# A change to a kernel

A Trainium2 kernel in raw Bass. Each change is traced through the code before it is run; then its result is given, and at the end why.

## The inputs

From the reference program:

~~~python
kernel_name = 'mk_gps_d1_gnn_r8_d510b8'
~~~

The reference program's inputs, by name, type and shape:

~~~text
x: float32 [2500, 512]
src: int32 [42500]
dst: int32 [42500]
edge_type_8: int32 [42500]
L0_gnn_W_self: float32 [512, 512]
L0_gnn_b_self: float32 [512]
L0_gnn_W_rel: float32 [16, 512, 512]
L0_gnn_b_rel: float32 [16, 512]
L0_mix_qkv_w: float32 [1536, 512]
L0_mix_qkv_b: float32 [1536]
L0_mix_out_w: float32 [512, 512]
L0_mix_out_b: float32 [512]
L0_mix_ln_gamma: float32 [512]
L0_mix_ln_beta: float32 [512]
L0_ffn_Ins_tk: float32 [1, 16, 512]
L0_ffn_gate_w: float32 [512, 8]
L0_ffn_expert_w: float32 [8, 512, 512]
L0_ffn_expert_b: float32 [8, 512]
L0_ffn_gamma_w: float32 [8, 512]
L0_ffn_beta_w: float32 [8, 512, 512]
L0_ffn_rmod_w: float32 [512, 8]
~~~

## The kernel

This version passes the check below. Parts that the changes do not touch are left out, as marked.

~~~python
from contextlib import ExitStack
import concourse.bass as bass
from concourse import mybir
F32 = mybir.dt.float32
F32R = mybir.dt.float32r
I32 = mybir.dt.int32
ALU = mybir.AluOpType
ACT = mybir.ActivationFunctionType
AX = mybir.AxisListType
P = 128
N = 2500
NT = 20
NPAD = NT * P
D = 512
KC = D // P
R = 8
NREL = 2 * R
# ... lines 18 to 23 left out
GT = 2 * ST
IT = 44
SPI = ST // IT
# ... lines 27 to 32 stand in the diff
SR = 4
# ... lines 34 to 40 stand in the diff
        sems = {}
        def sem(name):
# ... lines 43 to 55 stand in the diff
        HS = sb("HS", [P, HB, D])
        Wraw = sb("Wraw", [P, 2, D])
        brd = sb("brd", [P, 2, D])
        tbl = sb("tbl", [P, GT, 2], I32)
        ident = sb("ident", [P, P])
        iotaf = sb("iotaf", [P, P])
        ltri = sb("ltri", [P, P])
        ones = sb("ones", [P, P])
# ... lines 64 to 70 left out
        rs = sb("rs", [P, NT])
# ... lines 72 to 76 left out
        nb = sb("nb", [P, NT])
# ... lines 78 to 83 left out
        stoff = sb("stoff", [1, ST], I32)
# ... lines 85 to 87 left out
        isum = sb("isum", [P, KC])
        rmg = sb("rmg", [P, KC, 3 * NX])
# ... lines 90 to 100 stand in the diff
        zb, zz, xmf, kt, vt, kE, kR, kb = (UM[:, i, :] for i in range(8))
        kvs = UM[:, 8, :].rearrange("p (k c) -> p k c", k=KC)
# ... lines 103 to 107 left out
        qT = UM[:, 15, :]
        bb = HS[:, 3, :]
# ... lines 110 to 116 stand in the diff
        eI = UM[:, 12:14, :].rearrange("p a b -> p (a b)").bitcast(I32)[:, 0:3 * EC].rearrange("p (a b) -> p a b", a=3)
        pay = msg[:, 0:2 * MC].rearrange("p (t c) -> p t c", c=2)
        adr = msg[:, 2 * MC:3 * MC]
        even = [G[:, 2 * u, :] for u in range(4)]
        odd = [G[:, 2 * u + 1, :] for u in range(4)] + [HS[:, u, :] for u in range(3)] + [UM[:, 14, :]]
        loc = tbl[:, :, :].bitcast(F32)
# ... lines 123 to 141 left out
        def xt(T, k, i):
            return T[:, k * NPAD + i * P:k * NPAD + (i + 1) * P]
        def xt3(T, i):
            return T[:, :].rearrange("p (k n) -> p k n", k=KC)[:, :, i * P:(i + 1) * P]
        def mw(T, q, k):
            return T[:, (q * KC + k) * D:(q * KC + k + 1) * D]
        def mx(T, s, k):
            o = 4 * KC * D + s * D + k * P
            return T[:, o:o + P]
# ... lines 151 to 163 stand in the diff
        wsrc = w_all.rearrange("m (k p) n -> (m k) p n", p=P)
        class Chain:
            def __init__(self, eng, name):
                self.eng, self.sem, self.n, self.base = eng, sem(name), 0, 0
            def __call__(self, ins):
                ins.then_inc(self.sem, 1)
                self.n += 1
                self.eng.wait_ge(self.sem, self.base + self.n)
# ... lines 172 to 178 left out
        def load_w(sp, q, k):
            sp.wait_ge(S("w_lo"), 4 * q + k + 1)
            row = wsrc[4 * q + k] if isinstance(q, int) else wsrc[bass.ds(4 * q + k, 1)].rearrange("a p n -> (a p) n")
            sp.dma_start(Wraw[:, k % 2, :], row).then_inc(S(f"w_raw{k % 2}"), 16)
        def hi_w(act, q, k, dst):
            act.wait_ge(S(f"w_raw{k % 2}"), 16 * (2 * q + k // 2 + 1))
            act.activation(dst, Wraw[:, k % 2, :], ACT.Copy).then_inc(S("w_hi"), 1)
        def lo_w(dve, q, k, dst, hi):
            dve.wait_ge(S("w_hi"), 4 * q + k + 1)
            dve.tensor_tensor(dst, Wraw[:, k % 2, :], hi.bitcast(F32), ALU.subtract).then_inc(S("w_lo"), 1)
        block = ctx.enter_context(nc.Block())
        @block.sync
        def _(sp):
# ... lines 192 to 201 left out
            sp.dma_start(acc[0:N - (NT - 1) * P, (NT - 1) * D:NT * D], x[(NT - 1) * P:N, :]).then_inc(S("x_in3"), 16)
            for k in range(2):
                load_w(sp, 0, k)
            sp.dma_start(brd[:, 0, :], b_all[0:1, :].to_broadcast([P, D])).then_inc(S("b_in0"), 16)
# ... lines 206 to 211 stand in the diff
                sp.dma_start(ap[:], v).then_inc(S("c_in"), 16)
            for j, v in enumerate((gate, rmod, gamw)):
                sp.dma_start(rmg[:, :, j * NX:(j + 1) * NX], v).then_inc(S("c_in"), 16)
            for g in range(4):
                sp.wait_ge(S("xn_ok"), g + 1)
                sp.dma_start(xn_d[5 * g * P:(5 * g + 5) * P, :].rearrange("(i p) d -> p i d", p=P),
                             acc[:, 5 * g * D:(5 * g + 5) * D].rearrange("p (i d) -> p i d", d=D)).then_inc(S("xn_out"), 16)
            def h_matrix(m, par, more=None):
                for k in range(2):
                    load_w(sp, m + 1, k)
                sp.wait_ge(S("h_ev"), CE + 20 * m)
                sp.dma_start(brd[:, 1 - par, :], b_all[bass.ds(m + 1, 1), :].to_broadcast([P, D])).then_inc(S(f"b_in{1 - par}"), 16)
                for i in range(NT):
                    sp.wait_ge(S("h_ev"), CE + 20 * m + i + 1)
                    sp.dma_start(h_d[bass.ds((m * NT + i) * P, P), :], HS[:, i % HB, :]).then_inc(S(f"h_out{i % HB}"), 16)
# ... lines 227 to 230 left out
            def load_x(i):
                rows = min(P, N - i * P)
                sp.dma_start(G[0:rows, i % 4, :], x[i * P:i * P + rows, :]).then_inc(S(f"xr{i % 4}"), 16)
# ... lines 234 to 260 left out
            def step(it, M=None, A=None, L=None, B=None, C=None, Q=None, U=None, O=None, V=None, Y=None):
# ... lines 262 to 272 left out
                if isinstance(it, int) and it == 22:
                    sp.wait_ge(S("m_k2"), NT)
                    sp.dma_start(brd[:, 0, :], b_all[WQ:WQ + 1, :].to_broadcast([P, D])).then_inc(S("mb_in"), 16)
# ... lines 276 to 281 left out
            def load_y(Y):
                sp.dma_start(yb, z_d[bass.ds(Y * P, P), :]).then_inc(S("y_in"), 16)
            def out_tile(Y):
                sp.wait_ge(S("m_y"), C1 + Y + 1)
                sp.dma_start(z_d[bass.ds(Y * P, P), :], yo).then_inc(S("z_out"), 16)
            schedule(sp, step)
            out_tile(NT - 2)
            load_y(NT - 1)
# ... lines 290 to 314 stand in the diff
        def _(pool):
            ch = Chain(pool, "pool_ch")
            def waited():
                pool.sem_inc(S("pool_waited"), 1)
            pool.memset(eI[:, 0:2, ECOL:EC], NPAD - 1).then_inc(S("e_dummy"), 2)
            pool.memset(eI[:, 2:3, ECOL:EC], 0).then_inc(S("e_dummy"), 1)
            pool.wait_ge(S("e_dummy"), 3)
            pool.memset(acc[64:P, (NT - 1) * D:NT * D], 0.0).then_inc(S("x_pad"), 1)
            pool.wait_ge(S("x_pad"), 1)
            ch(pool.memset(ltri[:], 1.0))
            pool.affine_select(out=ltri[:], in_=ltri[:], compare_op=ALU.is_gt, fill=0.0, base=0,
                               pattern=[[1, P]], channel_multiplier=-1)
            pool.memset(ones[:], 1.0).then_inc(S("k_cst"), 1)
            ch(pool.memset(ident[:], 0.0))
            pool.affine_select(out=ident[:], in_=ident[:], compare_op=ALU.not_equal, fill=1.0, base=0,
                               pattern=[[-1, P]], channel_multiplier=1).then_inc(S("k_id"), 1)
# ... lines 331 to 333 left out
            pool.iota(iotaf[:], pattern=[[1, P]], base=0, channel_multiplier=0,
                      allow_small_or_imprecise_dtypes=True).then_inc(S("k_iota"), 1)
            pool.iota(spf[0:1, 0:ST], pattern=[[1, ST]], base=0, channel_multiplier=0,
                      allow_small_or_imprecise_dtypes=True).then_inc(S("k_iota"), 1)
            pool.memset(mhalf[:], -0.5)
# ... lines 339 to 350 stand in the diff
            pool.wait_ge(S("adr"), 1)
            pool.wait_ge(S("t_init"), 16)
            def scatter(j):
                for h in range(2):
                    c = (2 * j + h) * SCH
                    if not isinstance(j, int):
# ... lines 357 to 362 left out
                    for u in range(SCH):
                        pool.indirect_dma_start(
                            out=tab_d, out_offset=bass.IndirectOffsetOnAxis(ap=scr_i[:, h, u:u + 1], axis=0),
                            in_=scr_v[:, h, u, :], in_offset=None).then_inc(S(f"sc{h}"), 16)
# ... lines 367 to 377 left out
            def gathers(it):
                for h in range(2):
                    if not isinstance(it, int):
                        for s in range(4 * h, 4 * h + 4):
                            pool.wait_ge(S(f"g_odd{s}"), 16 * it)
                            pool.wait_ge(S(f"g_even{s % 4}"), 16 * (2 * it + h - 1))
                        waited()
                    ch(pool.tensor_copy(idxr[:, h, :], tbl[:, bass.ds(16 * it + 8 * h, 8), 0]))
                    for u in range(8):
# ... lines 387 to 389 left out
                        pool.indirect_dma_start(
                            out=odd[s] if u % 2 else even[s % 4], out_offset=None, in_=h_d,
                            in_offset=bass.IndirectOffsetOnAxis(ap=idxr[:, h, u:u + 1], axis=0)
                        ).then_inc(S(f"g_odd{s}" if u % 2 else f"g_even{s % 4}"), 16)
            gathers(0)
            with pool.Fori(1, IT) as it:
                ch.enter(it - 1, 2)
                gathers(it)
                ch.leave(IT - 1)
# ... lines 399 to 404 stand in the diff
            def w_half(q, par, ks=range(KC)):
                for k in ks:
                    hi_w(act, q, k, Wh[:, par, k, :])
            for i in range(NT):
                act.wait_ge(S("t_pe"), i + 1)
                act.activation(xt3(xTh, i), psb[4 + i % 2][:].rearrange("p (k c) -> p k c", k=KC), ACT.Copy).then_inc(S("t_hi"), 1)
                if i in (4, 8, 12, 16):
                    w_half(0, 0, [i // 4 - 1])
            with act.Fori(0, NREL // 2) as j:
                for par in range(2):
                    act.wait_ge(S("h_pe"), C1 + NT * (2 * j + par))
                    w_half(2 * j + par + 1, 1 - par)
            def st_step(it, s):
                st = SPI * it + s
                act.wait_ge(S(f"g_even{s % 4}"), 16 * (2 * it + s // 4 + 1))
                act.wait_ge(S("st_pe"), CP - SR + st + 1)
                act.activation(cut(sph, xTh, s), even[s % 4], ACT.Copy).then_inc(S("st_hi"), 1)
            def z_part(A, tile):
                act.wait_ge(S("z_in"), 16 * (A + 1))
                act.wait_ge(S("m_tr"), C1 + A)
                act.activation(zz, zb, ACT.Identity, bias=nb2[:, bass.ds(tile, 1)],
                               scale=rs2[:, bass.ds(tile, 1)]).then_inc(S("m_z"), 1)
            def xm_part(A, last, n):
                act.wait_ge(S("m_tr"), C1 + A + 1)
                act.wait_ge(S("m_lo"), C1 + A)
                for k in range(KC):
                    xa = act.activation(xmf[:, k * P:(k + 1) * P], psb[4][:, k * P:(k + 1) * P], ACT.Identity,
                                        bias=bcol[:, k:k + 1], scale=gcol[:, k:k + 1])
# ... lines 433 to 436 left out
            def step(it, M=None, A=None, L=None, B=None, C=None, Q=None, U=None, O=None, V=None, Y=None):
                if not isinstance(it, int) and A is not None:
                    ch.enter(it - (LOOP2 if Q is not None else LOOP1), 1)
                for s in range(SPI):
# ... lines 441 to 446 left out
                    if s == 6 and B is not None:
                        act.wait_ge(S("m_k2"), B + 1)
                        act.activation(kE, kb, ACT.Exp, bias=vbias[:, bass.ds(B, 1)])
                        act.activation(kR, kb, ACT.Relu, bias=vbias[:, bass.ds(B, 1)]).then_inc(S("m_e"), 1)
                    if s == 6 and Q is not None:
                        act.wait_ge(S("m_k2"), NT + Q + 1)
                        act.activation(kE, kb, ACT.Exp)
                        act.activation(kR, kb, ACT.Relu).then_inc(S("m_e"), 1)
                    if s == 7 and A is not None:
                        if second(it, Q):
                            xm_part(A, "m_k", C1 + A) if Q is not None else xm_part(A, "m_p1", C1 + NT)
                        else:
# ... lines 459 to 465 stand in the diff
                        act.wait_ge(S("m_kv"), C1 + B)
                        act.activation(vt, psb[3][:], ACT.Copy).then_inc(S("m_v"), 1)
                    st_step(it, s)
                if not isinstance(it, int) and A is not None:
                    ch.leave(41 - LOOP2 if Q is not None else 21 - LOOP1)
            def o_hi(O):
                act.wait_ge(S("o_tr"), O + 1)
                act.wait_ge(S("o_p"), C1 + O)
                act.activation(mxs(xTh, 1), psb[7][:], ACT.Copy).then_inc(S("o_hi"), 1)
# ... lines 475 to 478 left out
            schedule(act, step)
            o_hi(NT - 1)
# ... lines 481 to 507 stand in the diff
                for k in range(KC):
                    a = pe.matmul(ps, lh(k), rh(k), start=(first and k == 0), stop=False)
                    a = pe.matmul(ps, lh(k), rl(k), start=False, stop=False)
                    a = pe.matmul(ps, ll(k), rh(k), start=False, stop=(last and k == KC - 1))
                return a
# ... lines 513 to 515 left out
            pe.matmul(psb[7][:, 32:32 + NT], ones[:], cnt[:], start=True, stop=True).then_inc(S("pre"), 1)
            pe.wait_ge(S("k_id"), 1)
            for i in range(NT):
                if i % 5 == 0:
                    pe.wait_ge(S("xn_ok"), i // 5 + 1)
                if i >= 2:
                    pe.wait_ge(S("t_lo"), i - 1)
# ... lines 523 to 525 left out
            pe.wait_ge(S("t_lo"), NT)
# ... lines 527 to 557 left out
            def step(it, M=None, A=None, L=None, B=None, C=None, Q=None, U=None, O=None, V=None, Y=None):
                for s in range(SPI):
# ... lines 560 to 600 left out
                    if s == 7 and O is not None:
                        if U is not None:
                            pe.wait_ge(S("q_t"), U + 1)
# ... lines 604 to 606 left out
                    if s == 7 and U is not None:
                        pe.wait_ge(S("kvs_ok"), 1)
                        pe.wait_ge(S("q_t"), U + 1)
                        if O is not None:
                            pe.wait_ge(S("o_n"), O + 1)
                        for k in range(KC):
                            c = slice(k * P, (k + 1) * P)
                            pe.matmul(psb[5][:, c], qT[:, c], kvs[:, k, :], start=(k == 0), stop=(k == KC - 1), skip_group_check=True)
                            a = pe.matmul(psb[6][:, 2 * k:2 * k + 2], qT[:, c], ks2[:, k, :], start=(k == 0), stop=(k == KC - 1), skip_group_check=True)
                        a.then_inc(S("o_pe"), 1)
                    st_step(it, s)
# ... lines 618 to 625 stand in the diff
            for k in range(KC):
                a = pe.matmul(psb[3][0:NX, 0:2], rmg[:, k, 2 * NX:3 * NX], isb[:, k, 0:2], start=(k == 0), stop=(k == KC - 1))
            a.then_inc(S("rg_pe"), 1)
            schedule(pe, step)
            o_proj(NT - 1)
# ... lines 631 to 691 stand in the diff
            dve.sem_inc(S("w_lo"), 2)
            dve.sem_inc(S("st_ev"), 2)
            dve.sem_inc(S("st_lo"), 4)
            dve.sem_inc(S("bw_used"), 2)
            dve.sem_inc(S("st_pe"), CP)
            dve.wait_ge(S("e_in"), 96)
            T = eI[:, 0:2, :].rearrange("p a b -> p (a b)")
            ti = tmp.bitcast(I32)
# ... lines 700 to 702 left out
            for b in range(NT):
                dve.tensor_scalar(msk, bk, float(b), None, ALU.is_equal, ALU.add, accum_out=cnt[:, b:b + 1]).then_inc(S("cnt"), 1)
# ... lines 705 to 736 left out
            def sort_ops():
# ... lines 738 to 742 left out
                si, mi = scn.bitcast(I32), msk.bitcast(I32)
# ... lines 744 to 769 left out
            def h_matrix(j, par, nxt=True, between=None, more=None):
                m = 2 * j + par
                dve.wait_ge(S(f"b_in{par}"), 16 * (j + 1))
                for i in range(NT):
# ... lines 774 to 779 left out
                    if nxt:
                        dve.wait_ge(S(f"h_out{i % HB}"), 16 * (5 * m + i // HB))
                    dst = HS[:, i % HB, :] if nxt else at(i)
                    dve.tensor_tensor(dst, psb[i % HB][:], brd[:, par, :], ALU.add).then_inc(S("h_ev"), 1)
# ... lines 784 to 794 left out
            with dve.Fori(2, NREL // 2) as mj:
                h_matrix(mj, 0)
# ... lines 797 to 804 stand in the diff
                              isum[:].unsqueeze(1).unsqueeze(3).to_broadcast([P, NX, KC, NX]), ALU.mult)
            for k in range(KC):
                a = dve.tensor_scalar(isb[:, k, :], ones[:], isum[:, k:k + 1], None, ALU.mult)
            a.then_inc(S("ib_ok"), 1)
            ch(dve.tensor_copy(gth[:], rmg[:, :, 0:NX]))
            dve.tensor_tensor(gtl[:], rmg[:, :, 0:NX], gth[:].bitcast(F32), ALU.subtract)
            dve.wait_ge(S("rs2"), 1)
            dve.scalar_tensor_tensor(nb2[:], mv2[:, :, 0], -1.0, rs2[:], ALU.mult, ALU.mult).then_inc(S("nb2"), 1)
# ... lines 813 to 815 left out
            def st_step(it, s):
# ... lines 817 to 821 left out
                dve.tensor_tensor(cut(spl, xTl, s), even[s % 4], cut(sph, xTh, s).bitcast(F32),
                                  ALU.subtract).then_inc(S("st_lo"), 1)
            def st_add(st, b):
                col = dve.value_load(stoff[0:1, bass.ds(st, 1)], min_val=0, max_val=(NT - 1) * D)
# ... lines 826 to 908 left out
            for st in (ST - 2, ST - 1):
                st_add(st, st % 2)
# ... lines 911 to 921 stand in the diff
                    dve.scalar_tensor_tensor(at(i), at(i), 0.0, HS[:, i % 3, :], ALU.max, ALU.add).then_inc(S("f_x1"), 1)
                    if i > 4 * g:
                        dve.wait_ge(S("f_x1"), i)
                        dve.bn_stats(stn[:, i - 1 - 4 * g, :], at(i - 1))
                dve.wait_ge(S("f_x1"), 4 * g + 4)
                ch(dve.bn_stats(stn[:, 3, :], at(4 * g + 3)))
                for i in range(4 * g, 4 * g + 4):
                    a = dve.bn_aggr(mv[:, i, :], stn[:, i - 4 * g, :])
                ch(a)
                q = slice(4 * g, 4 * g + 4)
                dve.tensor_scalar(ve[:, q], mv[:, q, 1], EPS, None, ALU.add).then_inc(S("f_ve"), 1)
            def nb_part(g):
                q = slice(4 * g, 4 * g + 4)
                dve.wait_ge(S("f_rs"), g + 1)
# ... lines 936 to 1010 stand in the diff
    import numpy as np
# ... lines 1012 to 1030 left out
    aps = [nc.dram_tensor(f"in_{k}", v.shape, mybir.dt.from_np(v.dtype), kind="ExternalInput").ap() for k, v in ins.items()]
    out = nc.dram_tensor("out_0", (N, D), F32, kind="ExternalOutput").ap()
    h_d = nc.dram_tensor("h_scratch", (NREL * NPAD, D), F32, kind="Internal").ap()
# ... lines 1034 to 1039 stand in the diff
~~~

## The check

Each version is built for the chip and then run in the instruction-level simulator with its race detector on. The run must end, and the outputs must be finite and agree with the reference within bounds. A version can fail by a data race, a semaphore race, a deadlock, NaN or inf, wrong values, a read of memory that it has not written, or a refusal by the build. The simulator fills memory that was never written with NaN and refuses most reads of bytes that still belong to an earlier tile.

## Change 1, to the kernel above

~~~diff
--- before.py
+++ after.py
@@ -27,6 +27,7 @@
 SCH = 9
 NX = 8
 NI = 16
+NSL = (2 * NPAD - NX) // P + NX
 EPS = 1e-5
 EPSN = 1e-8
 HB = 4
@@ -34,7 +35,7 @@
 assert SPI * IT == ST and MC % (2 * SCH) == 0
 SELF, WQ, WK, WV, WO, WX = 16, 17, 18, 19, 20, 21
 def build(nc, x, src, dst, et, w_all, b_all, gam_col, bet_col, insT, gate, rmod, gamw, betw, out,
-          h_d, xn_d, z_d, tab_d):
+          h_d, xn_d, z_d, tab_d, tok_d):
     with ExitStack() as ctx:
         def sb(name, shape, dt=F32):
             return ctx.enter_context(nc.sbuf_tensor(name, shape, dt))
@@ -43,13 +44,15 @@
             if name not in sems:
                 sems[name] = ctx.enter_context(nc.semaphore(name))
             return sems[name]
+        with nc.sbuf_tensor("We", [P, NX * KC, 2, D], F32R) as We:
+            pass
         xTh = sb("xTh", [P, KC * NPAD], F32R)
         xTl = sb("xTl", [P, KC * NPAD], F32R)
-        acc = sb("acc", [P, NT * D])
         with nc.sbuf_tensor("Wh", [P, 2, KC, D], F32R) as Wh, nc.sbuf_tensor("Wl", [P, 2, KC, D], F32R) as Wl:
             pass
         UM = sb("UM", [P, 16, D])
         G = sb("G", [P, 8, D])
+        acc = sb("acc", [P, NT * D])
         with nc.sbuf_tensor("sph", [P, 2, D], F32R) as sph, nc.sbuf_tensor("spl", [P, 2, D], F32R) as spl:
             pass
         msg = sb("msg", [P, 4 * D], I32)
@@ -90,11 +93,12 @@
         gth = sb("gth", [P, KC, NX], F32R)
         gtl = sb("gtl", [P, KC, NX], F32R)
         rg = sb("rg", [P, 2 * NX])
-        cgm = sb("cgm", [P, NX * NT])
+        cgw = sb("cgw", [P, 2, NT])
         rt = sb("rt", [P, 16, NX])
-        rtg = brd[:, 0, :].rearrange("p (t a e f) -> p t a e f", t=4, a=2, e=NX)
-        rtk = brd[:, 1, 0:4 * NX].rearrange("p (t e) -> p t e", t=4)
-        tri8 = sb("tri8", [P, NX, NX])
+        slot = sb("slot", [P, 2, NT], I32)
+        tokn = sb("tokn", [P, NT, 2], I32)
+        toks = sb("toks", [P, NSL, 2], I32)
+        ecol = sb("ecol", [1, NSL], I32)
         id8 = sb("id8", [P, NX, NX])
         g8 = sb("g8", [NX, 2])
         psb = [ctx.enter_context(nc.psum_tensor(f"ps{i}", [P, D], F32)) for i in range(8)]
@@ -110,7 +114,18 @@
         ohf = UM[:, 13, :].rearrange("p (a b) -> p a b", a=SR)
         ibr = UM[:, 12, 0:NX * KC * NX].rearrange("p (e k j) -> p e k j", e=NX, k=KC)
         isb = UM[:, 14, :].rearrange("p (k c) -> p k c", k=KC)
-        cT = G[:, 6, :]
+        cT = tbl[:, :, :].rearrange("p a b -> p (a b)").bitcast(F32)[:, 0:4 * P]
+        bf = brd[:, :, :].rearrange("p a b -> p (a b)")
+        nr = NT * NX
+        r_ex, r_c, r_rk, r_m, r_pos, r_tmp = (bf[:, i * nr:(i + 1) * nr] for i in range(6))
+        r_mx, r_sum = bf[:, 6 * nr:6 * nr + NT], bf[:, 6 * nr + NT:6 * nr + 2 * NT]
+        posf = bf[:, 6 * nr:6 * nr + 2 * NT].rearrange("p (j t) -> p j t", j=2)
+        r_gt = tbl[:, :, :].rearrange("p a b -> p (a b)").bitcast(F32)[:, 0:nr * NX].rearrange(
+            "p (t e j) -> p t e j", t=NT, e=NX)
+        def by_t(a):
+            return a.rearrange("p (t e) -> p t e", e=NX)
+        def by_e(a):
+            return a.rearrange("p (e t) -> p e t", e=NX)
         gf = G[:, :, :].rearrange("p a b -> p (a b)")
         bk, msk, scn, pos, tmp = (gf[:, i * MC:(i + 1) * MC] for i in range(5))
         spf = gf[:, 5 * MC:5 * MC + 2 * ST]
@@ -151,13 +166,12 @@
         def mxs(T, s):
             o = 4 * KC * D + s * D
             return T[:, o:o + D]
-        def rc(i):
-            return rt[:, 8 + i % 4, :]
         def at(i):
             return acc[:, i * D:(i + 1) * D]
         S = sem
         CE = HB
         C1, C16 = 1, 16
+        G_PAIR, G_BACK = 32 * IT, 16 * IT
         CP = 8
         def cut(T, X, s):
             return T[:, s % SR, :] if s % SR < 2 else mxs(X, s % SR)
@@ -206,6 +220,8 @@
             sp.wait_ge(S("t_fill"), 2)
             sp.dma_start(tab_d.rearrange("(p t) c -> p (t c)", p=P),
                          HS[:, :, :].rearrange("p a b -> p (a b)")[:, 0:2 * GT].bitcast(I32)).then_inc(S("t_init"), 16)
+            sp.wait_ge(S("k_tok"), 1)
+            sp.dma_start(tok_d.rearrange("(p t) c -> p t c", p=P), toks[:]).then_inc(S("tok_init"), 16)
             for k in range(2, KC):
                 load_w(sp, 0, k)
             for ap, v in ((gcol, gam_col), (bcol, bet_col), (ins_s, insT)):
@@ -290,25 +306,38 @@
             out_tile(NT - 1)
             sp.wait_ge(S("z_out"), C16 + 16 * NT)
             sp.wait_ge(S("st_ev"), 2 + ST)
-            for k in range(2):
-                load_w(sp, WX, k)
             for i in range(3):
                 sp.dma_start(HS[:, i % 3, :], z_d[i * P:(i + 1) * P, :]).then_inc(S(f"f_in{i % 3}"), 16)
-            for k in range(2, KC):
-                load_w(sp, WX, k)
-            for k in range(2):
-                load_w(sp, WX + 1, k)
-            for i in range(3, NT):
-                sp.wait_ge(S("f_x1"), i - 2)
-                sp.dma_start(HS[:, i % 3, :], z_d[i * P:(i + 1) * P, :]).then_inc(S(f"f_in{i % 3}"), 16)
-                if i in (15, 19):
-                    load_w(sp, WX + 1, 2 + (i == 19))
-            with sp.Fori(0, NX - 2) as e:
-                for k in range(KC):
-                    load_w(sp, WX + 2 + e, k)
+            def load_x(c):
+                load_w(sp, WX + c // KC, c % KC)
+            for c in range(2):
+                load_x(c)
+            for i in range(NT + 4):
+                if i + 3 < NT:
+                    sp.wait_ge(S("f_x1"), i + 1)
+                    sp.dma_start(HS[:, i % 3, :], z_d[(i + 3) * P:(i + 4) * P, :]).then_inc(S(f"f_in{i % 3}"), 16)
+                if i >= 4:
+                    sp.wait_ge(S("f_z"), i - 3)
+                    sp.dma_start(xn_d[(i - 4) * P:(i - 3) * P, :], G[:, (i - 4) % 8, :]).then_inc(S(f"f_st{(i - 4) % 8}"), 16)
+                if i >= 8:
+                    load_x(i - 6)
+            for c in range(NT - 2, NX * KC):
+                load_x(c)
+            sp.wait_ge(S("tok_sc"), 16 * 2 * NT)
+            sp.dma_start(toks[:], tok_d.rearrange("(p t) c -> p t c", p=P)).then_inc(S("tok_in"), 16)
+            y_t = h_d[0:NSL * P, :].rearrange("(p t) d -> t p d", p=P)
+            def store_y(i, u):
+                sp.wait_ge(S("e_cp"), i + 1)
+                dst = y_t[i] if isinstance(i, int) else y_t[bass.ds(i, 1)].rearrange("a p d -> (a p) d")
+                sp.dma_start(dst, Wraw[:, u % 2, :]).then_inc(S(f"y_out{u % 2}"), 16)
+            with sp.Fori(0, NSL // 4) as g:
+                for u in range(4):
+                    store_y(4 * g + u, u)
+            for i in range(NSL // 4 * 4, NSL):
+                store_y(i, i % 4)
             for i in range(NT):
                 rows = min(P, N - i * P)
-                sp.wait_ge(S("x_ev"), CE + NT * NX + i + 1)
+                sp.wait_ge(S("y_add"), 2 * i + 2)
                 sp.dma_start(out[i * P:i * P + rows, :], acc[0:rows, i * D:(i + 1) * D]).then_inc(S("out_ok"), 16)
             sp.wait_ge(S("out_ok"), 16 * NT)
         @block.gpsimd
@@ -339,12 +368,10 @@
             ch(pool.memset(vbias[:], 0.0))
             pool.affine_select(out=vbias[:, NT - 1:NT], in_=vbias[:, NT - 1:NT], compare_op=ALU.is_gt, fill=-1e30,
                                base=N - (NT - 1) * P, pattern=[[0, 1]], channel_multiplier=-1)
-            ch(pool.memset(tri8[:], 1.0))
-            pool.affine_select(out=tri8[:], in_=tri8[:], compare_op=ALU.is_gt, fill=0.0, base=0,
-                               pattern=[[1, NX], [-1, NX]], channel_multiplier=0)
             ch(pool.memset(id8[:], 0.0))
             pool.affine_select(out=id8[:], in_=id8[:], compare_op=ALU.not_equal, fill=1.0, base=0,
                                pattern=[[1, NX], [-1, NX]], channel_multiplier=0).then_inc(S("k_tri"), 1)
+            pool.memset(toks[:], 0).then_inc(S("k_tok"), 1)
             for g in range(4):
                 pool.wait_ge(S("ve"), g + 1)
                 pool.tensor_tensor(rs[:, 5 * g:5 * g + 5], ve[:, 5 * g:5 * g + 5], mhalf[:, 0:5], ALU.pow).then_inc(S("rs"), 1)
@@ -399,6 +426,33 @@
             for g in range(NT // 4):
                 pool.wait_ge(S("f_ve"), g + 1)
                 pool.tensor_tensor(rs[:, 4 * g:4 * g + 4], ve[:, 4 * g:4 * g + 4], mhalf[:, 0:4], ALU.pow).then_inc(S("f_rs"), 1)
+            pool.iota(tokn[:], pattern=[[P, NT], [0, 2]], base=0, channel_multiplier=1).then_inc(S("k_tokn"), 1)
+            pool.wait_ge(S("k_tokn"), 1)
+            pool.wait_ge(S("tok_init"), 16)
+            pool.wait_ge(S("slot"), 1)
+            for j in range(2):
+                for t in range(NT):
+                    pool.indirect_dma_start(
+                        out=tok_d, out_offset=bass.IndirectOffsetOnAxis(ap=slot[:, j, t:t + 1], axis=0),
+                        in_=tokn[:, t, :], in_offset=None).then_inc(S("tok_sc"), 16)
+            for s in range(8):
+                pool.wait_ge(S(f"f_st{s}"), 16 * ((NT + 7 - s) // 8))
+            pool.wait_ge(S("f_bp"), NT)
+            pool.wait_ge(S("tok_in"), 16)
+            for i in range(NSL):
+                if i >= 4:
+                    pool.wait_ge(S("e_tr"), i - 3)
+                pool.indirect_dma_start(
+                    out=HS[:, i % 4, :], out_offset=None, in_=xn_d,
+                    in_offset=bass.IndirectOffsetOnAxis(ap=toks[:, i, 0:1], axis=0)).then_inc(S(f"g_even{i % 4}"), 16)
+            for u in range(2):
+                pool.wait_ge(S(f"y_out{u}"), 16 * ((NSL + 1 - u) // 2))
+            for i in range(2 * NT):
+                if i >= 8:
+                    pool.wait_ge(S("y_add"), i - 7)
+                pool.indirect_dma_start(
+                    out=G[:, i % 8, :], out_offset=None, in_=h_d,
+                    in_offset=bass.IndirectOffsetOnAxis(ap=slot[:, i % 2, i // 2:i // 2 + 1], axis=0)).then_inc(S(f"g_odd{i % 8}"), 16)
         @block.scalar
         def _(act):
             ch = Chain(act, "act_ch")
@@ -459,7 +513,8 @@
                             xm_part(A, None if isinstance(A, int) and A == 0 else "m_p1", C1 + A)
                     if s == 7 and U is not None:
                         act.wait_ge(S("q_tr"), U + 1)
-                        act.wait_ge(S("o_pe"), U) if not isinstance(U, int) or U else None
+                        if not (isinstance(U, int) and U == 0):
+                            act.wait_ge(S("o_pe"), U)
                         act.activation(qT, psb[7][:], ACT.Copy).then_inc(S("q_t"), 1)
                     if s == 7 and B is not None:
                         act.wait_ge(S("m_p1"), C1 + B + 1)
@@ -481,27 +536,44 @@
             act.wait_ge(S("m_y"), C1 + NT)
             act.wait_ge(S("z_out"), C16 + 16 * NT)
             act.wait_ge(S("bb_ok"), 1)
-            w_half(WX, 0)
+            def hi_x(c):
+                hi_w(act, WX + c // KC, c % KC, We[:, c, 0, :])
             def zf(i):
                 if i % 4 == 0:
                     act.wait_ge(S("f_nb"), i // 4 + 1)
-                if i >= 4:
-                    act.wait_ge(S("f_tr"), i - 3)
-                act.activation(G[:, i % 4, :], at(i), ACT.Identity, bias=nb[:, i:i + 1], scale=rs[:, i:i + 1]).then_inc(S("f_z"), 1)
+                if i >= 8:
+                    act.wait_ge(S("f_tr"), i - 7)
+                    act.wait_ge(S(f"f_st{i % 8}"), 16 * (i // 8))
+                act.activation(G[:, i % 8, :], at(i), ACT.Identity, bias=nb[:, i:i + 1], scale=rs[:, i:i + 1]).then_inc(S("f_z"), 1)
             zf(0)
             for i in range(NT):
                 if i + 1 < NT:
                     zf(i + 1)
                 act.wait_ge(S("f_tr"), i + 1)
-                act.activation(xt3(xTh, i), psb[4 + i % 2][:].rearrange("p (k c) -> p k c", k=KC), ACT.Copy).then_inc(S("f_hi"), 1)
-                if i % 4 == 3:
-                    act.wait_ge(S("f_lg"), i // 4 + 1)
-                    act.activation(rt[:, 4:8, :], rt[:, 0:4, :], ACT.Exp).then_inc(S("f_ex"), 1)
-                    if i // 4 < 4:
-                        w_half(WX + 1, 1, [i // 4])
-            for e in range(2, NX):
-                act.wait_ge(S("x_pe"), NT * e)
-                w_half(WX + e, e % 2)
+                if i >= 2:
+                    act.wait_ge(S("f_gt"), i - 1)
+                act.activation(sph[:, i % 2, :], psb[4 + i % 2][:], ACT.Copy).then_inc(S("f_hi"), 1)
+                if i >= 4:
+                    hi_x(i - 4)
+            act.wait_ge(S("f_lg"), 1)
+            act.activation(r_ex, r_tmp, ACT.Exp).then_inc(S("f_ex"), 1)
+            for c in range(NT - 4, NX * KC):
+                if c == 28:
+                    for u in range(8):
+                        act.wait_ge(S(f"f_st{u}"), 16 * ((NT + 7 - u) // 8))
+                hi_x(c)
+            def e_hi(i, u, first=False):
+                act.wait_ge(S("e_tr"), i + 1)
+                if not first:
+                    act.wait_ge(S("e_pe"), i - 1)
+                act.activation(sph[:, u % 2, :], psb[4 + u % 2][:], ACT.Copy).then_inc(S("e_hi"), 1)
+            for i in range(4):
+                e_hi(i, i, first=i < 2)
+            with act.Fori(1, NSL // 4) as g:
+                for u in range(4):
+                    e_hi(4 * g + u, u)
+            for i in range(NSL // 4 * 4, NSL):
+                e_hi(i, i % 4)
         @block.tensor
         def _(pe):
             def three(ps, lh, ll, rh, rl, first=True, last=True):
@@ -618,8 +690,8 @@
             pe.wait_ge(S("h_ev"), CE + 20 * (NREL + 1))
             pe.wait_ge(S("zeros"), 1)
             for b in (5, 6):
-                pe.matmul(psb[b][:], ltri[:], qT, start=True, stop=False, skip_group_check=True)
-            pe.matmul(psb[7][0:NX, :], ltri[:, 0:NX], qT, start=True, stop=False, skip_group_check=True)
+                pe.matmul(psb[b][:], qT[:, 0:P], qT, start=True, stop=False, skip_group_check=True)
+            pe.matmul(psb[7][0:NX, :], qT[:, 0:NX], qT, start=True, stop=False, skip_group_check=True)
             pe.wait_ge(S("ib_ok"), 1)
             for k in range(KC):
                 pe.matmul(psb[2][:, 0:2 * NX], isb[:, k, :], rmg[:, k, NX:3 * NX], start=(k == 0), stop=(k == KC - 1))
@@ -631,61 +703,72 @@
             pe.wait_ge(S("m_y"), C1 + NT)
             pe.wait_ge(S("st_ev"), 2 + ST)
             pe.wait_ge(S("bb_ok"), 1)
-            def product(i, par):
-                return three(psb[i % HB][:], lambda k: xt(xTh, k, i), lambda k: xt(xTl, k, i),
-                             lambda k: Wh[:, par, k, :], lambda k: Wl[:, par, k, :])
-            def expert(e, par):
-                pe.wait_ge(S("w_lo"), 2 + 4 * (WX + e + 1))
-                for i in range(NT):
-                    pe.wait_ge(S("x_ev"), NT * (e + 1) + i + 1)
-                    product(i, par).then_inc(S("x_pe"), 1)
-            def tr_gate(g):
-                for i in range(4 * g, 4 * g + 4):
-                    pe.wait_ge(S("f_z"), i + 1)
-                    if i >= 2:
-                        pe.wait_ge(S("f_lo"), i - 1)
-                    for k in range(KC):
-                        a = pe.transpose(psb[4 + i % 2][:, k * P:(k + 1) * P], G[:, i % 4, k * P:(k + 1) * P], ident[:])
-                    a.then_inc(S("f_tr"), 1)
-                    if i >= 4 * g + 1:
-                        gate_i(i - 1)
-                gate_i(4 * g + 3)
+            def cut4(T, u):
+                return lambda k: T[:, u % 2, k * P:(k + 1) * P]
             def gate_i(i):
                 pe.wait_ge(S("f_lo"), i + 1)
-                if i % 4 == 0 and i:
-                    pe.wait_ge(S("f_lg"), i // 4)
-                j = i % 4
-                a = three(psb[6][:, j * NX:(j + 1) * NX], lambda k: xt(xTh, k, i), lambda k: xt(xTl, k, i),
-                          lambda k: gth[:, k, :], lambda k: gtl[:, k, :])
-                if j == 3:
-                    a.then_inc(S("f_gt"), 1)
-            tr_gate(0)
+                three(psb[6][:, i * NX:(i + 1) * NX], cut4(sph, i), cut4(spl, i),
+                      lambda k: gth[:, k, :], lambda k: gtl[:, k, :]).then_inc(S("f_gt"), 1)
+            for i in range(NT):
+                pe.wait_ge(S("f_z"), i + 1)
+                if i >= 2:
+                    pe.wait_ge(S("f_lo"), i - 1)
+                for k in range(KC):
+                    a = pe.transpose(psb[4 + i % 2][:, k * P:(k + 1) * P], G[:, i % 8, k * P:(k + 1) * P], ident[:])
+                a.then_inc(S("f_tr"), 1)
+                if i:
+                    gate_i(i - 1)
+            gate_i(NT - 1)
+            pe.wait_ge(S("f_cnt"), 1)
+            pe.matmul(psb[5][:, 0:NX], ltri[:], rt[:, 0, :], start=True, stop=True)
+            pe.matmul(psb[5][:, 32:32 + NX], ones[:], rt[:, 0, :], start=True, stop=True).then_inc(S("f_pre"), 1)
             for g in range(NT // 4):
-                if g + 1 < NT // 4:
-                    tr_gate(g + 1)
-                pe.wait_ge(S("f_c"), g + 1)
+                if g:
+                    pe.wait_ge(S("f_ct"), g)
                 for j in range(4):
-                    a = pe.transpose(psb[7][0:NX, j * P:(j + 1) * P], rc(4 * g + j), ident[:])
+                    a = pe.transpose(psb[7][0:NX, j * P:(j + 1) * P], by_t(r_c)[:, 4 * g + j, :], ident[:])
                 a.then_inc(S("f_c1"), 1)
-                if g == 0:
-                    pe.wait_ge(S("w_lo"), 2 + 4 * (WX + 1))
+                pe.wait_ge(S("f_ct"), g + 1)
                 for i in range(4 * g, 4 * g + 4):
-                    pe.wait_ge(S("x_ev"), 2 * i + 1)
-                    three(psb[2 * i % HB][:], lambda k: xt(xTh, k, i), lambda k: xt(xTl, k, i),
-                          lambda k: Wh[:, 0, k, :], lambda k: Wl[:, 0, k, :]).then_inc(S("x_pe"), 1)
-                    pe.wait_ge(S("f_ct"), g + 1)
-                    pe.wait_ge(S("x_ev"), 2 * i + 2)
-                    pe.matmul(psb[(2 * i + 1) % HB][:], cT[0:NX, (i % 4) * P:(i % 4 + 1) * P], bb[0:NX, :],
-                              start=True, stop=True).then_inc(S("x_pe"), 1)
-            with pe.Fori(0, (NX - 2) // 2) as j:
-                expert(2 * j + 1, 1)
-                expert(2 * j + 2, 0)
-            expert(NX - 1, 1)
+                    if i >= HB:
+                        pe.wait_ge(S("f_ba"), i - HB + 1)
+                    pe.matmul(psb[i % HB][:], cT[0:NX, (i % 4) * P:(i % 4 + 1) * P], bb[0:NX, :],
+                              start=True, stop=True).then_inc(S("f_bp"), 1)
+            pe.wait_ge(S("f_ba"), NT)
+            pe.wait_ge(S("e_col"), 1)
+            def e_tr(i, u, turn):
+                pe.wait_ge(S(f"g_even{u}"), G_PAIR + 16 * (turn + 1))
+                if not (isinstance(i, int) and i < 2):
+                    pe.wait_ge(S("e_lo"), i - 1)
+                for k in range(KC):
+                    a = pe.transpose(psb[4 + u % 2][:, k * P:(k + 1) * P], HS[:, u, k * P:(k + 1) * P], ident[:])
+                a.then_inc(S("e_tr"), 1)
+            def e_mul(i, u):
+                col = pe.value_load(ecol[0:1, bass.ds(i, 1)], min_val=0, max_val=(NX - 1) * KC * 2 * D)
+                pe.wait_ge(S("e_lo"), i + 1)
+                if not (isinstance(i, int) and i < 4):
+                    pe.wait_ge(S("e_cp"), i - 3)
+                wf = We[:, :, :, :].rearrange("p c h d -> p (c h d)")
+                three(psb[u][:], cut4(sph, u), cut4(spl, u),
+                      lambda k: wf[:, bass.ds(col + 2 * k * D, D)],
+                      lambda k: wf[:, bass.ds(col + (2 * k + 1) * D, D)]).then_inc(S("e_pe"), 1)
+            e_tr(0, 0, 0)
+            pe.wait_ge(S("w_lo"), 2 + 4 * (WX + NX))
+            for i in range(4):
+                e_tr(i + 1, (i + 1) % 4, (i + 1) // 4)
+                e_mul(i, i)
+            with pe.Fori(1, NSL // 4) as g:
+                for u in range(4):
+                    e_tr(4 * g + u + 1, (u + 1) % 4, g + (u + 1) // 4)
+                    e_mul(4 * g + u, u)
+            for i in range(NSL // 4 * 4, NSL):
+                if i + 1 < NSL:
+                    e_tr(i + 1, (i + 1) % 4, (i + 1) // 4)
+                e_mul(i, i % 4)
         @block.vector
         def _(dve):
             ch = Chain(dve, "dve_ch")
             dve.sem_inc(S("h_ev"), HB)
-            dve.sem_inc(S("x_ev"), HB)
             for name in ("m_tr", "m_y", "h_pe", "m_lo", "m_p1", "m_k", "m_hi", "m_v", "m_kv", "m_z", "o_lo", "o_p"):
                 dve.sem_inc(S(name), C1)
             dve.sem_inc(S("z_out"), C16)
@@ -797,8 +880,7 @@
                 h_matrix(mj, 1)
             dve.wait_ge(S("xn_out"), 64)
             h_matrix(NREL // 2, 0, nxt=False)
-            dve.memset(qT, 0.0)
-            dve.memset(ltri[:], 0.0).then_inc(S("zeros"), 1)
+            dve.memset(qT, 0.0).then_inc(S("zeros"), 1)
             ch(dve.tensor_reduce(isum[:], ins_s[:], AX.X, ALU.add))
             ch(dve.tensor_scalar(isum[:], isum[:], 1.0 / NI, None, ALU.mult))
             dve.tensor_tensor(ibr, id8[:].unsqueeze(2).to_broadcast([P, NX, KC, NX]),
@@ -911,11 +993,8 @@
             y(NT - 2)
             o_lo(NT - 1)
             y(NT - 1)
-            def lo_x(e, k):
-                lo_w(dve, WX + e, k, Wl[:, e % 2 if isinstance(e, int) else pr, k, :],
-                     Wh[:, e % 2 if isinstance(e, int) else pr, k, :])
-            for k in range(KC):
-                lo_x(0, k)
+            def lo_x(c):
+                lo_w(dve, WX + c // KC, c % KC, We[:, c, 1, :], We[:, c, 0, :])
             def x_part(g):
                 for i in range(4 * g, 4 * g + 4):
                     dve.wait_ge(S(f"f_in{i % 3}"), 16 * (i // 3 + 1))
@@ -936,75 +1015,109 @@
                 dve.scalar_tensor_tensor(nb[:, q], mv[:, q, 0], -1.0, rs[:, q], ALU.mult, ALU.mult).then_inc(S("f_nb"), 1)
             def t_lo(i):
                 dve.wait_ge(S("f_hi"), i + 1)
-                dve.tensor_tensor(xt3(xTl, i), psb[4 + i % 2][:].rearrange("p (k c) -> p k c", k=KC),
-                                  xt3(xTh, i).bitcast(F32), ALU.subtract).then_inc(S("f_lo"), 1)
-            def route(g):
-                lg, ex, c4 = rt[:, 0:4, :], rt[:, 4:8, :], rt[:, 8:12, :]
-                sm, rk = rt[:, 12, :], rtk
-                dve.wait_ge(S("f_gt"), g + 1)
-                ch(dve.tensor_tensor(lg, psb[6][:, 0:4 * NX].rearrange("p (t e) -> p t e", t=4),
-                                     rg[:, 0:NX].unsqueeze(1).to_broadcast([P, 4, NX]), ALU.add))
-                ch(dve.tensor_reduce(sm[:, 0:4], lg, AX.X, ALU.max))
-                dve.tensor_tensor(lg, lg, sm[:, 0:4].unsqueeze(2).to_broadcast([P, 4, NX]), ALU.subtract).then_inc(S("f_lg"), 1)
-                dve.wait_ge(S("f_ex"), g + 1)
-                ch(dve.tensor_reduce(sm[:, 4:8], ex, AX.X, ALU.add))
-                ch(dve.reciprocal(sm[:, 4:8], sm[:, 4:8]))
-                ch(dve.tensor_tensor(ex, ex, sm[:, 4:8].unsqueeze(2).to_broadcast([P, 4, NX]), ALU.mult))
-                for j in range(4):
-                    pj = ex[:, j:j + 1, :].to_broadcast([P, NX, NX])
-                    pi = ex[:, j, :].unsqueeze(2).to_broadcast([P, NX, NX])
-                    dve.tensor_tensor(rtg[:, j, 0], pj, pi, ALU.is_gt)
-                    a = dve.tensor_tensor(rtg[:, j, 1], pj, pi, ALU.is_equal)
-                ch(a)
-                ch(dve.tensor_tensor(rtg[:, :, 1], rtg[:, :, 1], tri8[:].unsqueeze(1).to_broadcast([P, 4, NX, NX]), ALU.mult))
-                ch(dve.tensor_tensor(rtg[:, :, 0], rtg[:, :, 0], rtg[:, :, 1], ALU.add))
-                ch(dve.tensor_reduce(rk, rtg[:, :, 0], AX.X, ALU.add))
-                if g:
-                    dve.wait_ge(S("f_c1"), g)
-                dve.scalar_tensor_tensor(c4, rk, 2.0, ex, ALU.is_lt, ALU.mult).then_inc(S("f_c"), 1)
-                dve.wait_ge(S("f_c"), g + 1)
-                ch(dve.tensor_tensor(cgm[:, :].rearrange("p (e i) -> p i e", i=NT)[:, 4 * g:4 * g + 4, :], c4,
-                                     rg[:, NX:2 * NX].unsqueeze(1).to_broadcast([P, 4, NX]), ALU.mult))
-            def x_add(n, i, c):
-                dve.wait_ge(S("x_pe"), n + 1)
-                dve.scalar_tensor_tensor(at(i), psb[n_bank(n, i)][:], cgm[:, bass.ds(c, 1)], at(i), ALU.mult, ALU.add).then_inc(S("x_ev"), 1)
-            def n_bank(n, i):
-                return n % HB if isinstance(n, int) else i % HB
+                dve.tensor_tensor(spl[:, i % 2, :], psb[4 + i % 2][:], sph[:, i % 2, :].bitcast(F32),
+                                  ALU.subtract).then_inc(S("f_lo"), 1)
             x_part(0)
             nb_part(0)
-            x_part(1)
-            nb_part(1)
-            for i in range(4):
-                t_lo(i)
-            route(0)
             for g in range(NT // 4):
-                if g + 2 < NT // 4:
-                    x_part(g + 2)
-                    nb_part(g + 2)
                 if g + 1 < NT // 4:
-                    for i in range(4 * g + 4, 4 * g + 8):
-                        t_lo(i)
-                    route(g + 1)
+                    x_part(g + 1)
+                    nb_part(g + 1)
+                for i in range(4 * g, 4 * g + 4):
+                    t_lo(i)
+                    if i >= 4:
+                        lo_x(i - 4)
+            dve.wait_ge(S("f_gt"), NT)
+            lg = r_tmp
+            ch(dve.tensor_tensor(by_t(lg), by_t(psb[6][:, 0:nr]), rg[:, 0:NX].unsqueeze(1).to_broadcast([P, NT, NX]), ALU.add))
+            ch(dve.tensor_reduce(r_mx, by_t(lg), AX.X, ALU.max))
+            dve.tensor_tensor(by_t(lg), by_t(lg), r_mx.unsqueeze(2).to_broadcast([P, NT, NX]), ALU.subtract).then_inc(S("f_lg"), 1)
+            dve.wait_ge(S("f_ex"), 1)
+            ch(dve.tensor_reduce(r_sum, by_t(r_ex), AX.X, ALU.add))
+            ch(dve.reciprocal(r_sum, r_sum))
+            ch(dve.tensor_tensor(by_t(r_ex), by_t(r_ex), r_sum.unsqueeze(2).to_broadcast([P, NT, NX]), ALU.mult))
+            for e in range(NX):
+                if e:
+                    dve.tensor_tensor(r_gt[:, :, e, 0:e], by_t(r_ex)[:, :, 0:e], by_t(r_ex)[:, :, e:e + 1].to_broadcast([P, NT, e]), ALU.is_ge)
+                a = dve.tensor_tensor(r_gt[:, :, e, e:NX], by_t(r_ex)[:, :, e:NX], by_t(r_ex)[:, :, e:e + 1].to_broadcast([P, NT, NX - e]), ALU.is_gt)
+            ch(a)
+            ch(dve.tensor_reduce(by_t(r_rk), r_gt, AX.X, ALU.add))
+            rk_et = r_rk.rearrange("p (t e) -> p e t", e=NX)
+            ch(dve.tensor_scalar(by_e(r_m), rk_et, 2.0, None, ALU.is_lt))
+            dve.tensor_reduce(rt[:, 0, :], by_e(r_m), AX.X, ALU.add).then_inc(S("f_cnt"), 1)
+            ch(dve.tensor_tensor_scan(r_pos, r_m, r_m, 0.0, ALU.add, ALU.max))
+            dve.wait_ge(S("f_cnt"), 1)
+            ch(dve.tensor_tensor_scan(rt[:, 1, :], rt[:, 0, :], rt[:, 0, :], 0.0, ALU.add, ALU.max))
+            ch(dve.scalar_tensor_tensor(r_c, r_rk, 2.0, r_ex, ALU.is_lt, ALU.mult))
+            ri = rt[:, 2, :].bitcast(I32)
+            dve.wait_ge(S("f_pre"), 1)
+            ch(dve.tensor_scalar(ri, psb[5][:, 32:32 + NX], float(P - 1), None, ALU.add))
+            ch(dve.tensor_scalar(ri, ri, 7, None, ALU.arith_shift_right))
+            ch(dve.tensor_copy(rt[:, 3, :], ri))
+            ch(dve.tensor_tensor_scan(rt[:, 4, :], rt[:, 3, :], rt[:, 3, :], 0.0, ALU.add, ALU.max))
+            ch(dve.tensor_tensor(rt[:, 3, :], rt[:, 4, :], rt[:, 3, :], ALU.subtract))
+            ch(dve.scalar_tensor_tensor(rt[:, 5, :], rt[:, 3, :], float(P), psb[5][:, 0:NX], ALU.mult, ALU.add))
+            ch(dve.tensor_tensor(rt[:, 5, :], rt[:, 5, :], rt[:, 1, :], ALU.subtract))
+            ch(dve.tensor_tensor(rt[:, 5, :], rt[:, 5, :], rt[:, 0, :], ALU.add))
+            ch(dve.tensor_tensor(by_e(r_pos), by_e(r_pos), rt[:, 5, :].unsqueeze(2).to_broadcast([P, NX, NT]), ALU.add))
+            for j in range(2):
+                ch(dve.tensor_scalar(by_e(r_m), rk_et, float(j), None, ALU.is_equal))
+                ch(dve.tensor_tensor(r_tmp, r_m, r_pos, ALU.mult))
+                ch(dve.tensor_reduce(posf[:, j, :], r_tmp.rearrange("p (e t) -> p t e", e=NX), AX.X, ALU.add))
+            si, mi, ti = (rt[:, 6 + 3 * i:6 + 3 * i + 3, :].bitcast(I32).rearrange("p a b -> p (a b)") for i in range(3))
+            for j in range(2):
+                ch(dve.tensor_scalar(si[:, 0:NT], posf[:, j, :], -1.0, float(NSL * P - 1), ALU.add, ALU.min))
+                dve.tensor_scalar(mi[:, 0:NT], si[:, 0:NT], P - 1, None, ALU.bitwise_and)
+                ch(dve.tensor_scalar(ti[:, 0:NT], si[:, 0:NT], 7, None, ALU.arith_shift_right))
+                a = dve.scalar_tensor_tensor(slot[:, j, :], mi[:, 0:NT], float(NSL), ti[:, 0:NT], ALU.mult, ALU.add)
+                if j == 0:
+                    ch(a)
+            a.then_inc(S("slot"), 1)
+            for g in range(NT // 4):
                 dve.wait_ge(S("f_c1"), g + 1)
                 dve.tensor_copy(cT[0:NX, :], psb[7][0:NX, :]).then_inc(S("f_ct"), 1)
                 for i in range(4 * g, 4 * g + 4):
-                    x_add(2 * i, i, i)
-                    dve.wait_ge(S("x_pe"), 2 * i + 2)
-                    dve.wait_ge(S("x_ev"), HB + 2 * i + 1)
-                    dve.tensor_tensor(at(i), at(i), psb[(2 * i + 1) % HB][:], ALU.add).then_inc(S("x_ev"), 1)
+                    dve.wait_ge(S("f_bp"), i + 1)
+                    dve.tensor_tensor(at(i), at(i), psb[i % HB][:], ALU.add).then_inc(S("f_ba"), 1)
                 if g < 4:
-                    lo_x(1, g)
-            def expert(e, par, nxt=True):
-                dve.wait_ge(S("x_ev"), HB + NT * (e + 1))
-                for i in range(NT):
-                    x_add(NT * (e + 1) + i, i, e * NT + i)
-                    if nxt and i % 5 == 3:
-                        k = i // 5
-                        lo_w(dve, WX + e + 1, k, Wl[:, 1 - par, k, :], Wh[:, 1 - par, k, :])
-            with dve.Fori(0, (NX - 2) // 2) as j:
-                expert(2 * j + 1, 1)
-                expert(2 * j + 2, 0)
-            expert(NX - 1, 1, nxt=False)
+                    for c in range(NT - 4 + 4 * g, NT + 4 * g):
+                        lo_x(c)
+            ch(dve.tensor_tensor(by_t(r_ex), by_t(r_ex), rg[:, NX:2 * NX].unsqueeze(1).to_broadcast([P, NT, NX]), ALU.mult))
+            for j in range(2):
+                ch(dve.scalar_tensor_tensor(r_tmp, r_rk, float(j), r_ex, ALU.is_equal, ALU.mult))
+                ch(dve.tensor_reduce(cgw[:, j, :], by_t(r_tmp), AX.X, ALU.add))
+            ec = r_tmp[0:1, 0:NSL]
+            ch(dve.memset(ec, 0.0))
+            for e in range(1, NX):
+                ch(dve.scalar_tensor_tensor(ec, iotaf[0:1, 0:NSL], rt[0:1, 3, e:e + 1], ec, ALU.is_ge, ALU.add))
+            dve.tensor_scalar(ecol[:], ec, float(KC * 2 * D), None, ALU.mult).then_inc(S("e_col"), 1)
+            def e_lo(i, u):
+                dve.wait_ge(S("e_hi"), i + 1)
+                dve.tensor_tensor(spl[:, u % 2, :], psb[4 + u % 2][:], sph[:, u % 2, :].bitcast(F32),
+                                  ALU.subtract).then_inc(S("e_lo"), 1)
+            def e_copy(i, u, n=None):
+                dve.wait_ge(S("e_pe"), i + 1)
+                if n is not None:
+                    dve.wait_ge(S(f"y_out{u % 2}"), 16 * n)
+                dve.tensor_copy(Wraw[:, u % 2, :], psb[u][:]).then_inc(S("e_cp"), 1)
+            e_lo(0, 0)
+            for i in range(4):
+                e_lo(i + 1, (i + 1) % 4)
+                e_copy(i, i, i // 2 if i >= 2 else None)
+            with dve.Fori(1, NSL // 4) as g:
+                for u in range(4):
+                    e_lo(4 * g + u + 1, (u + 1) % 4)
+                    e_copy(4 * g + u, u, 2 * g + u // 2)
+            for i in range(NSL // 4 * 4, NSL):
+                if i + 1 < NSL:
+                    e_lo(i + 1, (i + 1) % 4)
+                e_copy(i, i % 4, i // 2)
+            for i in range(2 * NT):
+                j, t = i % 2, i // 2
+                dve.wait_ge(S(f"g_odd{i % 8}"), G_BACK + 16 * (i // 8 + 1))
+                if j:
+                    dve.wait_ge(S("y_add"), i)
+                dve.scalar_tensor_tensor(at(t), G[:, i % 8, :], cgw[:, j, t:t + 1], at(t), ALU.mult, ALU.add).then_inc(S("y_add"), 1)
 def kernel(x, src, dst, edge_type_8, L0_gnn_W_self, L0_gnn_b_self, L0_gnn_W_rel, L0_gnn_b_rel, L0_mix_qkv_w,
            L0_mix_qkv_b, L0_mix_out_w, L0_mix_out_b, L0_mix_ln_gamma, L0_mix_ln_beta, L0_ffn_Ins_tk, L0_ffn_gate_w,
            L0_ffn_expert_w, L0_ffn_expert_b, L0_ffn_gamma_w, L0_ffn_beta_w, L0_ffn_rmod_w):
@@ -1034,6 +1147,7 @@
     xn_d = nc.dram_tensor("xn_scratch", (NPAD, D), F32, kind="Internal").ap()
     z_d = nc.dram_tensor("z_scratch", (NPAD, D), F32, kind="Internal").ap()
     tab_d = nc.dram_tensor("table_scratch", (GT * P, 2), I32, kind="Internal").ap()
-    build(nc, *aps, out, h_d, xn_d, z_d, tab_d)
+    tok_d = nc.dram_tensor("pair_scratch", (NSL * P, 2), I32, kind="Internal").ap()
+    build(nc, *aps, out, h_d, xn_d, z_d, tab_d, tok_d)
     r = run(nc, [{f"in_{k}": v for k, v in ins.items()}], core_ids=[0])
     return r.results[0]["out_0"]
~~~

### Trace

1. Hunks in order.
 - NSL = (5120-8)//128 + 8 = 39 + 8 = 47; DRAM `tok_d` is added.
 - `We` is opened and closed before `xTh`; `acc` moves after `G`.
 - `cgm`, `tri8`, `rtg`, `rtk` go; `cgw`, `slot`, `tokn`, `toks`, `ecol` come.
 - `cT` moves to `tbl`; routing views `r_*` sit on `brd`, `r_gt` on `tbl`.
 - SP: `toks` init, weight loads, `xn_d` stores, `tok_in`, `y_out`, output on `y_add`.
 - Pool: `k_tok`, `tokn`, pair scatter, token gathers into HS, result gathers into G.
 - ACT: `We` hi halves, `zf` over 8 G slots, one Exp, `e_hi`.
 - PE: zero matmuls from `qT`, gates in psb[6], prefix matmuls in psb[5], transposes of `r_c`, bias products, `e_tr`, `e_mul`.
 - DVE: `ltri` is no longer zeroed; routing over all 20 tiles at once, `lo_x`, `e_lo`, `e_copy`, final sums.

2. Space. `We` is 32·2·512·4 = 131072 bytes. `xTh` and `xTl` are 40960 each, `UM` 32768, `G` 16384: 131072 together, so with `acc` moved away `We` covers exactly those four. Small tensors: out 640 + 256, in 160·3 + 376 + 188 = 1044. The growth is about 150 bytes.

3. Does a `We` write hit live data? Chunk c is 4096 bytes: c 0–9 in `xTh`, 10–19 `xTl`, 20–27 `UM`, 28–31 `G`. The gate now reads `sph`/`spl`, so the transposed x is not needed. For G, ACT at `c == 28` waits every `f_st{u}` to 16·((27-u)//8), which is 48 for u 0–3 and 32 for u 4–7, matching 20 stores; `f_tr` 20 was already waited. Chunks 28–31 close. Result gathers into G wait the full `y_out` counts, which follow all `e_cp` and so all `e_pe`.

4. Can the weight stream lock up? SP at i=8 first waits `f_x1` 9 to load tile 11, then `f_z` 5, then `load_x(2)` waits `w_lo` for chunk 0. DVE runs `x_part(2)` at g=1 before `t_lo(4)` and `lo_x(0)`, so `f_x1` 9 comes first; its tile 11 is issued before `load_x(2)`. At i=12 `f_x1` 13 needs `x_part(3)`, which follows `lo_x(3)`, whose load was issued at i=9. ACT's `zf(8)` needs `f_st0` 16, issued at SP i=4. At the last trips the loads for c = 18 on follow in the same order as `lo_x`. No cycle is seen.

5. Views. `r_*` take 6·160 = 960 floats, `r_mx`/`r_sum` 960–1000, inside the 1024 of `brd`; `posf` reuses 960–1000 after both are dead. `tbl` has GT = 2·352 = 704, hence 1408 words; `r_gt` needs 1280, `cT` 512. `cT` is written by DVE after the `r_gt` reduce, which is chained. `rt` rows 6–14 give 24 words each for `si`, `mi`, `ti`, against 20 used.

6. `ltri`: the zero fill is removed and the zero matmuls take `qT[:, 0:P]` instead, so `ltri` still holds the mask for the prefix matmul. `qT` is zeroed with `zeros` incremented, which PE waits for. Closed by that wait.

7. Prefix matmuls in psb[5]: PE waits `f_cnt` 1, incremented by `dve.tensor_reduce(rt[:, 0, :], ...)`. Earlier readers of bank 5 (tile 19) are behind `f_lo` 20, awaited in `gate_i(19)`. The two outputs sit in columns 0–7 and 32–39; each is a closed group, so the second start clears bits but not data, as the PSUM page of the Trainium skill states. DVE reads them after `f_pre`.

8. Transposes of the coefficients. After the `f_pre` matmul PE goes straight into
 `for g in range(NT // 4):` / `if g: pe.wait_ge(S("f_ct"), g)` / `pe.transpose(psb[7][0:NX, ...], by_t(r_c)[:, 4 * g + j, :], ident[:])`.
 Who writes `r_c`, and does PE wait for it? The writer is
 `ch(dve.scalar_tensor_tensor(r_c, r_rk, 2.0, r_ex, ALU.is_lt, ALU.mult))`.
 In DVE order: reduce with `f_cnt`, the scan into `r_pos`, a wait on `f_cnt`, the scan into `rt[:, 1, :]`, then `r_c`. So `r_c` is written after the only increment PE awaited. Its own increment goes to `dve_ch`, which PE never waits on here. The removed code had `pe.wait_ge(S("f_c"), g + 1)` in this place; no successor stands in the hunk.

9. Could `f_pre` close it? That runs from PE to DVE: DVE waits `f_pre` after issuing `r_c`. It orders the matmuls before later DVE work, not `r_c` before the transposes. For g=0 there is no `f_ct` wait; for g=1, `f_ct` 1 comes from a DVE copy issued after `r_c`, so only g=0 is exposed. The architecture page of the Trainium skill says engines run in parallel and synchronise only through semaphores. The four g=0 transposes read columns 0–31 of `r_c` in `brd` while DVE still has two scans over 160 and 8 elements before its write. Two tiny matmuls do not cover that, and nothing orders the pair anyway.

10. Remaining places. `g_even{u}` reaches 32·44 = 1408 = `G_PAIR` before the token gathers; `g_odd{s}` 16·44 = 704 = `G_BACK`. `e_tr` i waits `e_lo` i-1, freeing bank 4 + i%2; `e_mul` i waits `e_cp` i-3 for psb[u]. HS gathers wait `f_bp` 20, so `bb` in HS slot 3 has been read. `Wraw` becomes staging after all `lo_x`, which DVE's later `dve_ch` waits cover. `toks` init is behind `k_tok`, and scatter waits `tok_init` and `slot`. Gathers of h_d wait both `y_out` totals, 16·24 and 16·23, equal to 47 stores.

11. Weighing: streaming, aliasing and final sums hold by the waits quoted. The g=0 transpose of `r_c` has no ordering with its writer on any schedule, and the read comes ahead of the write in likely time. The race detector should report it before the values are compared; a wrong bias term would be only the later symptom. The forecast is a data race on `r_c` in `brd` between PE and DVE.

Verdict before the run: it fails with a data race (chance of passing: 4 in 100).

### Result

The version failed with a data race.

~~~text
RaceCondition: Single-core race (core 0)
WRITE(brd) without proper synchronization with prior op READ(brd) which is PE instruction #7184, but this WRITE is only synchronized with PE instructions through #7181.
Prior Instruction I-5876 :  PE Matmult out=[dt.float32@ps7_set:[[512, 8], [1, 128]]] in=[dt.float32@ident_set:[[128, 128], [1, 128]], dt.float32@brd_set+160:[[1024, 128], [1, 8]]] start_tensor_calc=True stop_tensor_calc=True is_transpose=True tile_size=(128, 32) tile_position=(0, 0) 
Current Instruction I-11145 : DVE TensorScalarPtr wait:S[dve_ch]>=218 out=[dt.float32@brd_set+160:[[1024, 128], [1, 160]]] in=[dt.float32@brd_set+320:[[1024, 128], [1, 160]], 2, dt.float32@brd_set:[[1024, 128], [1, 160]]] op0=AluOpType.is_lt reverse0=False op1=AluOpType.mult reverse1=False apply_transpose=False is_tensor_scalar_addr=False is_scalar_tensor_tensor=True is_tensor_tensor_scan=False negate_second_output=False  update:S[dve_ch]++1
~~~

## Trying a fix

Step 8 found this fault. The message's PE transpose reads `brd_set+160`, tile 0 of `r_c`, and the DVE write there follows `dve_ch` 218, knowing PE only through #7181, not #7184. The write must complete before `f_cnt`, on which PE already waits.

~~~diff
--- before.py
+++ after.py
@@ -1045,9 +1045,9 @@
             rk_et = r_rk.rearrange("p (t e) -> p e t", e=NX)
             ch(dve.tensor_scalar(by_e(r_m), rk_et, 2.0, None, ALU.is_lt))
+            ch(dve.scalar_tensor_tensor(r_c, r_rk, 2.0, r_ex, ALU.is_lt, ALU.mult))
             dve.tensor_reduce(rt[:, 0, :], by_e(r_m), AX.X, ALU.add).then_inc(S("f_cnt"), 1)
             ch(dve.tensor_tensor_scan(r_pos, r_m, r_m, 0.0, ALU.add, ALU.max))
             dve.wait_ge(S("f_cnt"), 1)
             ch(dve.tensor_tensor_scan(rt[:, 1, :], rt[:, 0, :], rt[:, 0, :], 0.0, ALU.add, ALU.max))
-            ch(dve.scalar_tensor_tensor(r_c, r_rk, 2.0, r_ex, ALU.is_lt, ALU.mult))
             ri = rt[:, 2, :].bitcast(I32)
             dve.wait_ge(S("f_pre"), 1)
~~~

`r_c` depends only on `r_rk` and `r_ex`, both complete by then. Its chain wait precedes the reduce, so PE's wait for `f_cnt` 1 covers all 20 transposes. The chain count, semaphore set and space stay the same, and no wait gains a cycle. The remaining risk is a later race or a value fault in the pair gathers or expert loop, which the first stop could have hidden; their printed counts agree. Chance of passing: 77 in 100.

The patched version passed the check.

The run confirms that the reordered `r_c` write satisfies the check, though the patched version was not run on a chip. The patch cures the fault: PE's wait on `f_cnt` now covers `r_c`. "The write must complete before `f_cnt`" is too strong: a separate awaited increment would also order the pair. The moved line also makes the prefix matmuls, which do not need `r_c`, wait for it.

## Why change 1 failed

The deciding rule is on the architecture page of the Trainium skill: engines run in parallel and are ordered only by semaphores. Before the change, the `r_c` counterpart `c4` was written with an `f_c` increment, and `pe.wait_ge(S("f_c"), g + 1)` stood before the transposes. A chip could be harmed, since the transposes can take old `brd` contents and give wrong bias coefficients.

The trace in hindsight. Steps 8 and 9 decided it: they named the writer, the reader, the missing `f_c` wait and the exposed g=0 transposes, and the message names that very pair.

Step 9's expectation that the read comes ahead of the write is borne out by the message, which lists the transpose as the prior operation. The pass of the patched version, in the simulator, fits the closures of steps 3, 4 and 10. The start values 1408 and 704 in step 10 rest on gather counts whose loop lines are partly left out, though 32·44 and 16·44 agree with the constants.

To carry over. When a rewrite replaces a per-group semaphore by one earlier event, check that the write of each buffer the other engine reads is complete when that increment comes, or is covered by another increment that the reader awaits, since an increment on an earlier instruction of the same engine does not cover a later write.
